# A change to a kernel

A Trainium2 kernel in Tile for eight cores. Each change is traced through the code before it is run; then its result is given, and at the end why.

## The reference

~~~python
import numpy as np
import jax
import jax.numpy as jnp
def _softmax(x, axis=-1):
    return jax.nn.softmax(x, axis=axis)
def _gelu(x):
    return jax.nn.gelu(x, approximate=True)
def _silu(x):
    return jax.nn.silu(x)
def _sigmoid(x):
    return jax.nn.sigmoid(x)
def _layernorm(x, axis=-1, eps=1e-05):
    m = jnp.mean(x, axis=axis, keepdims=True)
    v = jnp.var(x, axis=axis, keepdims=True)
    return (x - m) / jnp.sqrt(v + eps)
def _scatter_add(tgt, idx, src, axis=0):
    return tgt.at[idx].add(src)
def _segment_sum(src, seg, n):
    return jax.ops.segment_sum(src, seg, n)
kernel_name = 'mk_flamingo_gated_d1_seqx_r2_99710b'
def setup_float32(seed: int=0):
    np.random.seed(seed)
    _w = jnp.asarray
    def _rec_inputs():
        import jax
        import jax.numpy as jnp
        _rk = jax.random.key(0)
        x = -0.000125 + 0.9999 * jax.random.normal(jax.random.fold_in(_rk, 1), (4, 2048, 512), jnp.float32)
        _lenS = 2048 - jax.random.randint(jax.random.fold_in(_rk, 7), (4,), 0, max(1, 2048 // 4) + 1, jnp.int32)
        _lenS2 = 77 - jax.random.randint(jax.random.fold_in(_rk, 8), (4,), 0, max(1, 77 // 4) + 1, jnp.int32)
        _ctx_1024P = jax.random.normal(jax.random.fold_in(_rk, 11), (4, 16, 512), jnp.float32)
        _ctx_1024c = jax.random.dirichlet(jax.random.fold_in(_rk, 511), 0.3 * jnp.ones((16,), jnp.float32), (4, 77))
        _ctx_1024t = jnp.einsum('bsk,bkd->bsd', _ctx_1024c, _ctx_1024P)
        _ctx_1024t = _ctx_1024t * jax.lax.rsqrt(jnp.mean(jnp.square(_ctx_1024t)) + 1e-12) * 0.953939
        ctx_1024 = 4.13588e-05 + 0.999923 * (_ctx_1024t + 0.3 * jax.random.normal(jax.random.fold_in(_rk, 611), (4, 77, 512), jnp.float32))
        _g = jax.random.normal(jax.random.fold_in(_rk, 9001), (2, 1), jnp.float32)
        _g = jnp.sign(_g) * jnp.maximum(jnp.abs(_g), 1.0) + (_g == 0) * 1.0
        g_xattn = _g[0]
        g_ffn = _g[1]
        return (x, ctx_1024, g_xattn, g_ffn)
    x, ctx_1024, g_xattn, g_ffn = _rec_inputs()
    def _L0_xattn_setup():
        import jax, jax.numpy as jnp
        import numpy as np
        key = jax.random.key(0)
        k1, k2 = jax.random.split(key)
        hidden_states = jax.random.normal(k1, (8, 2048, 512), dtype=jnp.float32)
        visual_hidden_state = jax.random.normal(k2, (8, 512, 512), dtype=jnp.float32)
        return {'hidden_states': hidden_states, 'visual_hidden_state': visual_hidden_state}
    _L0_xattn_all = _L0_xattn_setup()
    _L0_xattn_in = {k: v for k, v in _L0_xattn_all.items() if k in ()}
    del _L0_xattn_all
    def _L0_ffn_setup():
        import jax, jax.numpy as jnp
        import numpy as np
        ALPHA = 1.0
        key = jax.random.key(0)
        ks = jax.random.split(key, 7)
        B, S, IN, OUT = (8, 4096, 512, 512)
        RANK, DDIM, UDIM = (4, 100, 50)
        return {'hidden_states': jax.random.normal(ks[0], (B, S, IN), dtype=jnp.float32), 'W': jax.random.normal(ks[1], (OUT, IN), dtype=jnp.float32) * 0.02, 'b': jax.random.normal(ks[2], (OUT,), dtype=jnp.float32) * 0.02, 'lora_down': jax.random.normal(ks[3], (RANK, DDIM), dtype=jnp.float32) * 0.1, 'lora_up': jax.random.normal(ks[4], (UDIM, RANK), dtype=jnp.float32) * 0.1, 'down_aux': jax.random.normal(ks[5], (DDIM, IN), dtype=jnp.float32) * 0.03, 'up_aux': jax.random.normal(ks[6], (OUT, UDIM), dtype=jnp.float32) * 0.03}
    _L0_ffn_all = _L0_ffn_setup()
    _L0_ffn_in = {k: v for k, v in _L0_ffn_all.items() if k in ('W', 'b', 'lora_down', 'lora_up', 'down_aux', 'up_aux')}
    del _L0_ffn_all
    return {'x': x, 'ctx_1024': ctx_1024, 'g_xattn': g_xattn, 'g_ffn': g_ffn, 'L0_ffn_W': _L0_ffn_in['W'], 'L0_ffn_b': _L0_ffn_in['b'], 'L0_ffn_lora_down': _L0_ffn_in['lora_down'], 'L0_ffn_lora_up': _L0_ffn_in['lora_up'], 'L0_ffn_down_aux': _L0_ffn_in['down_aux'], 'L0_ffn_up_aux': _L0_ffn_in['up_aux']}
def reference_float32(x, ctx_1024, g_xattn, g_ffn, L0_ffn_W, L0_ffn_b, L0_ffn_lora_down, L0_ffn_lora_up, L0_ffn_down_aux, L0_ffn_up_aux):
    import jax
    import jax.numpy as jnp
    def _L0_xattn_ref(hidden_states, visual_hidden_state):
        import jax, jax.numpy as jnp
        import numpy as np
        fusion_scores = jnp.einsum('bsd,bvd->bsv', hidden_states, visual_hidden_state)
        fusion_probs = jax.nn.softmax(fusion_scores, axis=-1)
        fusion_output = jnp.einsum('bsv,bvd->bsd', fusion_probs, visual_hidden_state)
        return fusion_output
    def _L0_ffn_ref(hidden_states, W, b, lora_down, lora_up, down_aux, up_aux):
        import jax, jax.numpy as jnp
        import numpy as np
        ALPHA = 1.0
        lilora_weight = up_aux @ (lora_up @ (lora_down @ down_aux))
        base = jnp.einsum('bsi,oi->bso', hidden_states, W) + b
        delta = jnp.einsum('bsi,oi->bso', hidden_states, lilora_weight)
        return base + ALPHA * delta
    x = x + jnp.tanh(g_xattn[0]) * _L0_xattn_ref(_layernorm(x, axis=-1), ctx_1024)
    x = x + jnp.tanh(g_ffn[0]) * _L0_ffn_ref(_layernorm(x, axis=-1), L0_ffn_W, L0_ffn_b, L0_ffn_lora_down, L0_ffn_lora_up, L0_ffn_down_aux, L0_ffn_up_aux)
    return x
_drawn_inputs = setup_float32
def setup_float32(seed=0):
    import zlib
    import numpy as np
    out = dict(_drawn_inputs(seed))
    spreads = {}
    factors = {'L0_ffn_b': 4.324,
     'L0_ffn_lora_down': 3.111,
     'L0_ffn_lora_up': 3.38,
     'L0_ffn_down_aux': 3.202,
     'L0_ffn_up_aux': 3.347}
    for name, (base, spread) in spreads.items():
        noise = np.random.default_rng([zlib.crc32(name.encode()), seed]).standard_normal(out[name].shape)
        drawn = base * np.exp(spread * noise) if base else spread * noise
        out[name] = jnp.asarray(drawn.astype(out[name].dtype))
    for name, factor in factors.items():
        out[name] = (out[name] * factor).astype(out[name].dtype)
    return out
def setup_inputs():
    return {k: jnp.asarray(v).astype(jnp.bfloat16) for k, v in setup_float32(0).items()}
def reference(**inputs):
    out = reference_float32(**{k: v.astype(jnp.float32) for k, v in inputs.items()})
    return jax.tree.map(lambda v: v.astype(jnp.bfloat16), out)
~~~

## The kernel

This version passes the check below.

~~~python
from concourse import bass, mybir
from concourse.libnrt import PhysicalAddress, get_dma_mask_from_physical, logical_to_physical_core_id
AF = mybir.ActivationFunctionType
ALU = mybir.AluOpType
BF = mybir.dt.bfloat16
F32 = mybir.dt.float32
ET = mybir.EngineType
R, T, P, D, V = 8, 8, 128, 512, 77
VE = V + 2
EPS = 1e-5
ARMS = 128
UP = 72
def input_shard_spec():
    return {
        "x": (("core_a", "core_b"), "hbm", None),
        "ctx_1024": (("core_a", "core_b"), None, None),
    }
def kernel(tc, ins, outs):
    nc = tc.nc
    with (
        tc.sbuf_pool(name="const", bufs=1) as cp,
        tc.sbuf_pool(name="work", bufs=3) as wp,
        tc.psum_pool(name="ps", bufs=1) as pp,
        tc.manual_schedule(engines={ET.PE, ET.DVE, ET.Activation, ET.SP, ET.Pool}),
        nc.allow_non_contiguous_dma(reason="50x4 factor read transposed"),
    ):
        body(nc, tc, cp, wp, pp, ins, outs)
class Planner:
    HOP = {ET.PE: 0.21, ET.Activation: 0.20, ET.DVE: 0.20, ET.Pool: 0.2}
    OWN = {ET.PE: 0.0, ET.Activation: 0.14, ET.DVE: 0.12, ET.Pool: 0.1}
    def __init__(self):
        self.ops, self.writer, self.readers = [], {}, {}
    def load(self, buf, at):
        self.ops.append(dict(eng=None, dur=0.0, fn=None, deps=set(), at=at, due=None))
        self.writer[buf] = len(self.ops) - 1
        self.readers[buf] = []
    def either(self, ac, dv, fn, r=(), w=()):
        i = len(self.ops)
        on_dve = i in ON_DVE
        self.add(ET.DVE if on_dve else ET.Activation, dv if on_dve else ac, lambda: fn(on_dve), r=r, w=w)
        self.ops[i]["alt"] = {ET.Activation: ac, ET.DVE: dv}
    def add(self, eng, dur, fn, r=(), w=(), due=None, at=0.0):
        i, deps = len(self.ops), set()
        for b in r:
            if b in self.writer:
                deps.add(self.writer[b])
        for b in w:
            if b in self.writer:
                deps.add(self.writer[b])
            deps.update(self.readers.get(b, ()))
        deps.discard(i)
        self.ops.append(dict(eng=eng, dur=dur, fn=fn, deps=deps, at=at, due=due))
        for b in r:
            self.readers.setdefault(b, []).append(i)
        for b in w:
            self.writer[b], self.readers[b] = i, []
    def hop(self, a, b):
        if a["eng"] is None:
            return 0.0
        return self.OWN[b["eng"]] if a["eng"] == b["eng"] else self.HOP[b["eng"]]
    def emit(self, order, filler):
        if not order:
            order = [i for i, o in enumerate(self.ops) if o["eng"] is not None]
        for i in order:
            filler() if i < 0 else self.ops[i]["fn"]()
ON_DVE = {24, 35, 62, 84, 111, 179, 205, 231, 244, 267}
ORDER = [
    20, -1, -1, -1, -1, -1, -1, -1, -1, -1, -1, -1, -1, -1, -1, -1, -1, -1, -1, -1, -1, 36, 21, 22, 30, 37, 38,
    -1, -1, 23, 31, 25, 24, -1, -1, -1, 34, 39, 26, 40, 27, 41, 43, 28, 35, 42, 32, 51, 29, 44, 54, 33, 45, 60,
    63, 46, 87, 89, 61, 64, 52, 88, 47, 55, 62, 57, 53, 58, 48, 113, 90, 94, 56, 71, 141, 49, 75, 92, 95, 50, 65,
    91, 93, 115, 66, 59, 76, 77, 96, 69, 72, 80, 84, 67, 97, 68, 114, 73, 81, 98, 116, 142, 74, 82, 99, 120, 70,
    245, 78, 83, 100, 118, 129, 144, 79, 85, 119, 103, 101, 145, 121, 139, 143, 117, 104, 122, 105, 86, 123, 107,
    102, 140, 108, 124, 125, 109, 111, 146, 110, 126, 106, 127, 165, 147, 130, 112, 131, 166, 128, 133, 137, 148,
    134, 167, 149, 172, 135, 132, 168, 150, 173, 136, 154, 151, 170, 138, 171, 174, 152, 193, 191, 153, 181, 175,
    169, 156, 158, 194, 192, 159, 155, 176, 195, 160, 157, 177, 196, 161, 198, 219, 197, 217, 162, 178, 163, 199,
    180, 220, 179, 221, 218, 200, 164, 201, 182, 243, 246, 222, 185, 207, 247, 248, 202, 186, 183, 223, 203, 249,
    224, 187, 244, 184, 189, 204, 225, 226, 188, 206, 205, 227, 190, 208, 228, 209, 211, 210, 229, 215, 233, 212,
    230, 250, 213, 231, 259, 214, 251, 235, 252, 234, 216, 253, 232, 241, 237, 254, 238, 255, 236, 239, 256, 240,
    258, 257, 242, 260, 261, 263, 262, 264, 267, 265, 266, 268,
]
def body(nc, tc, sp, wp, pp, ins, outs):
    x = ins["x"].rearrange("b s d -> (b s) d").rearrange("(p t) d -> p t d", p=P)
    ctx = ins["ctx_1024"].rearrange("b s d -> (b s) d")
    out = outs[0].rearrange("b s d -> (b s) d").rearrange("(r p t) d -> p r t d", r=R, p=P)
    W = ins["L0_ffn_W"].rearrange("(c p) i -> p c i", p=P)
    upa = ins["L0_ffn_up_aux"].rearrange("(c p) u -> p c u", p=P)
    def sb(shape, dt, name):
        return sp.tile(shape, dt, name=name)
    every = sb([P, T, R, D], BF, "every")
    x_sb = [sb([P, n, D], BF, f"x_sb{i}") for i, n in enumerate((1, 1, 2, 4))]
    y_sb = [sb([P, D], BF, f"y{t}") for t in range(T)]
    W_sb = [sb([P, D], BF, f"w{c}") for c in range(4)]
    C = sb([VE, D], BF, "C")
    Cc = sb([V, D], BF, "Cc")
    ident = sb([P, P], BF, "ident")
    gx = sb([P, 2], BF, "gx")
    ld = sb([4, 100], BF, "ld")
    luT = sb([4, UP], BF, "luT")
    da = sb([100, D], BF, "da")
    ua = sb([P, 4, UP], BF, "ua")
    warm = sb([P, 256], BF, "warm")
    def xt(t):
        k, o = ((0, 0), (1, 0), (2, 0), (2, 1), (3, 0), (3, 1), (3, 2), (3, 3))[t]
        return x_sb[k][:, o]
    nc.scalar.preload_act_table_set("natural_log_exp_and_others")
    nc.vector.memset(luT[:, 50:UP], 0.0)
    nc.vector.memset(ua[:, :, 50:UP], 0.0)
    nc.vector.memset(ident[:], 1.0)
    nc.vector.memset(warm[:], 0.0)
    nc.vector.memset(C[64:VE, :], 0.0)
    nc.sync.dma_start(out=Cc[:], in_=ctx)
    nc.sync.dma_start(out=x_sb[0][:], in_=x[:, 0:1])
    nc.sync.dma_start(out=ld[:], in_=ins["L0_ffn_lora_down"][:, :])
    nc.sync.dma_start(out=da[:], in_=ins["L0_ffn_down_aux"][:, :])
    nc.sync.dma_start(out=ua[:, :, 0:50], in_=upa)
    for c in range(4):
        nc.sync.dma_start(out=W_sb[c][:], in_=W[:, c])
    nc.sync.dma_start(out=x_sb[1][:], in_=x[:, 1:2])
    nc.sync.dma_start(out=C[0:V, :], in_=ctx)
    nc.sync.dma_start(out=C[V + 1 : V + 2, :], in_=ins["L0_ffn_b"][:].unsqueeze(0))
    nc.sync.dma_start(out=x_sb[2][:], in_=x[:, 2:4])
    nc.sync.dma_start(out=x_sb[3][:], in_=x[:, 4:8])
    nc.gpsimd.dma_start(out=luT[:, 0:50], in_=ins["L0_ffn_lora_up"][:, :].rearrange("u r -> r u"))
    nc.gpsimd.dma_start(out=gx[:, 0:1], in_=ins["g_xattn"][:].unsqueeze(0).to_broadcast([P, 1]))
    nc.gpsimd.dma_start(out=gx[:, 1:2], in_=ins["g_ffn"][:].unsqueeze(0).to_broadcast([P, 1]))
    nc.gpsimd.affine_select(out=ident[:], in_=ident[:], pattern=[[-1, P]], compare_op=ALU.is_equal,
                            fill=0.0, base=0, channel_multiplier=1)
    eps = sb([P, 1], F32, "eps")
    nc.vector.memset(eps[:], EPS)
    cT = sb([P, 4, VE], BF, "cT")
    nc.vector.memset(cT[:, :, V : V + 1], 1.0)
    nc.vector.memset(cT[:, :, V + 1 : VE], 0.0)
    pl = Planner()
    for buf, at in (("Cc", 2.25), ("x0", 2.8), ("ld", 2.85), ("da", 3.5), ("ua", 3.85), ("w0", 4.35), ("w1", 4.75),
                    ("w2", 5.15), ("w3", 5.55), ("x1", 5.95), ("C", 6.25), ("x2", 7.2), ("x3", 7.2), ("x4", 8.8),
                    ("x5", 8.8), ("x6", 8.8), ("x7", 8.8), ("luT", 2.95), ("gx", 4.0), ("ident", 2.6)):
        pl.load(buf, at)
    bank = [pp.tile([P, D], F32, name=f"bank{k}") for k in range(8)]
    tp = bank[6][:].bitcast(BF).rearrange("p (k c q) -> p k c q", k=2, c=4)
    mp = bank[7][:].bitcast(BF)
    warm_ps = bank[0][:, 0:P]
    def filler():
        nc.tensor.matmul(warm_ps, lhsT=warm[:, 0:P], rhs=warm[:, 0:P], start=True, stop=True)
    NB = 4
    def rot(shape, dt, name, n=NB):
        return [sb(shape, dt, f"{name}_{k}") for k in range(n)]
    xT, E, pT, u = rot([P, 4, P], BF, "xT"), rot([P, V], BF, "E"), rot([VE, P], BF, "pT"), rot([P, D], F32, "u")
    PXa = sb([P, NB, VE], BF, "PX")
    PX = [PXa[:, k] for k in range(NB)]
    mv, b6 = rot([P, 2], F32, "mv"), rot([P, 6], F32, "b6")
    ln0, rs, nb, sm, v1, ln1, r2 = (rot([P, 1], F32, n) for n in ("ln0", "rs", "nb", "sm", "v1", "ln1", "r2"))
    pj = rot([P, V], F32, "pj")
    tg = sb([P, 2], F32, "tg")
    t1, t2 = tg[:, 0:1], tg[:, 1:2]
    WT = sb([P, 4, D], BF, "WT")
    WTc = WT[:].rearrange("p i (c q) -> p i c q", c=4)
    CW = sb([VE, D], BF, "CW")
    G = sb([V, V], BF, "G")
    A = sb([100, UP], BF, "A")
    M = sb([UP, D], BF, "M")
    uT = sb([UP, 4, P], BF, "uT")
    cb6, cmv, cc = sb([V, 6], F32, "cb6"), sb([V, 2], F32, "cmv"), sb([V, D], BF, "cc")
    ge = sb([P, 2], F32, "ge")
    def cp(dve, out, in_, scale=None):
        if dve:
            nc.vector.tensor_scalar_mul(out, in_, scale) if scale is not None else nc.vector.tensor_copy(out, in_)
        else:
            nc.scalar.mul(out, in_, scale) if scale is not None else nc.scalar.copy(out, in_)
    DV, AC, PEN = ET.DVE, ET.Activation, ET.PE
    DUE0, STEP = 9.0, 2.6
    def tile_front(t):
        k, q, Sb = t % NB, t % 2, 4 + t % 2
        kk = lambda n: f"{n}{k}"
        S = bank[Sb][:, 0:V]
        def f():
            for ic in range(4):
                nc.tensor.transpose(tp[:, q, ic, :], xt(t)[:, ic * P : (ic + 1) * P], ident[:])
        pl.add(PEN, 0.22, f, r=[f"x{t}", "ident"], w=["b6"])
        pl.either(0.48, 0.335, lambda v: cp(v, xT[k][:], tp[:, q]), r=["b6"], w=[kk("xT")])
        pl.add(DV, 0.60, lambda: nc.vector.bn_stats(b6[k][:], xt(t)), r=[f"x{t}"], w=[kk("b6")])
        pl.add(DV, 0.075, lambda: nc.vector.bn_aggr(mv[k][:], b6[k][:]), r=[kk("b6")], w=[kk("mv")])
        pl.add(DV, 0.07, lambda: nc.vector.tensor_scalar_mul(PX[k][:, V : V + 1], mv[k][:, 0:1], -1.0),
               r=[kk("mv")], w=[kk("pxm")])
        pl.add(AC, 0.19, lambda: nc.scalar.activation(out=ln0[k][:], in_=mv[k][:, 1:2], func=AF.Ln, bias=eps[:]),
               r=[kk("mv")], w=[kk("ln0")])
        pl.add(AC, 0.10, lambda: nc.scalar.activation(out=rs[k][:], in_=ln0[k][:], func=AF.Exp, scale=-0.5),
               r=[kk("ln0")], w=[kk("rs")])
        def f():
            for ic in range(4):
                nc.tensor.matmul(S, lhsT=xT[k][:, ic, :], rhs=cT[:, ic, 0:V], start=ic == 0, stop=ic == 3)
        pl.add(PEN, 0.14, f, r=[kk("xT"), "cT"], w=[f"b{Sb}"])
        pl.add(DV, 0.145, lambda: nc.vector.reduce_max(out=nb[k][:], in_=S, axis=mybir.AxisListType.X, negate=True),
               r=[f"b{Sb}"], w=[kk("nb")])
        pl.add(DV, 0.07, lambda: nc.vector.tensor_mul(nb[k][:], nb[k][:], rs[k][:]),
               r=[kk("nb"), kk("rs")], w=[kk("nb")])
        pl.add(AC, 0.40, lambda: nc.scalar.activation(out=E[k][:], in_=S, func=AF.Exp, scale=rs[k][:], bias=nb[k][:],
                                                      accum_out=sm[k][:]),
               r=[f"b{Sb}", kk("nb"), kk("rs")], w=[kk("E"), kk("sm")])
        pl.add(DV, 0.075, lambda: nc.vector.reciprocal(sm[k][:], sm[k][:]), r=[kk("sm")], w=[kk("sm")])
        pl.add(DV, 0.23, lambda: nc.vector.tensor_scalar(out=PX[k][:, 0:V], in0=E[k][:], scalar1=sm[k][:],
                                                         scalar2=t1, op0=ALU.mult, op1=ALU.mult),
               r=[kk("E"), kk("sm"), "tg"], w=[kk("px")])
        pts = mp[0:VE, q * P : (q + 1) * P]
        pl.add(PEN, 0.06, lambda: nc.tensor.transpose(pts, PX[k], ident[:]),
               r=[kk("px"), kk("pxm"), "pxt", "ident"], w=["b7"])
        pl.either(0.16, 0.14, lambda v: cp(v, pT[k][:], pts), r=["b7"], w=[kk("pT")])
    def tile_back(t):
        k, q, Sb, Zb, Ub = t % NB, t % 2, 4 + t % 2, t % 2, 2 + t % 2
        kk = lambda n: f"{n}{k}"
        S, Z, U = bank[Sb][:, 0:V], bank[Zb][:], bank[Ub][:]
        H = [slice(0, 256), slice(256, 512)] if t == 0 else [slice(0, 512)]
        zb = [f"b{Zb}", f"b{Zb}h"] if t == 0 else [f"b{Zb}"]
        if t == 0:
            z_open = []
            for c in range(4):
                def f(c=c):
                    for ic in range(4):
                        nc.tensor.matmul(Z.rearrange("p (c q) -> p c q", c=4)[:, c], lhsT=xT[k][:, ic, :],
                                         rhs=WTc[:, ic, c], start=not z_open, stop=False,
                                         skip_group_check=True)
                        z_open.append(c)
                pl.add(PEN, 0.22, f, r=[kk("xT"), f"WT{c}"], w=zb)
        else:
            def f():
                for ic in range(4):
                    nc.tensor.matmul(Z, lhsT=xT[k][:, ic, :], rhs=WT[:, ic, :], start=ic == 0, stop=False)
            pl.add(PEN, 0.86, f, r=[kk("xT"), "WT0", "WT1", "WT2", "WT3"], w=[f"b{Zb}", f"b{Zb}h"])
        pl.add(PEN, 0.22, lambda: nc.tensor.matmul(U, lhsT=ident[:], rhs=xt(t), start=True, stop=False),
               r=[f"x{t}", "ident"], w=[f"b{Ub}", f"b{Ub}h"])
        pl.add(PEN, 0.04, lambda: nc.tensor.matmul(S, lhsT=pT[k][0:V, :], rhs=G[:], start=False, stop=True,
                                                   skip_group_check=True),
               r=[kk("pT"), "G"], w=[f"b{Sb}"])
        pl.add(PEN, 0.22, lambda: nc.tensor.matmul(U, lhsT=pT[k][:], rhs=C[:], start=False, stop=True),
               r=[kk("pT"), "C"], w=[f"b{Ub}"])
        for h, sl in enumerate(H):
            pl.add(PEN, 0.22 / len(H), lambda sl=sl: nc.tensor.matmul(
                Z[:, sl], lhsT=pT[k][:], rhs=CW[:, sl], start=False, stop=True, skip_group_check=t == 0),
                r=[kk("pT"), f"CW{h}"] if t == 0 else [kk("pT"), "CW0", "CW1"], w=[zb[h]])
        pl.add(DV, 0.21, lambda: nc.vector.tensor_tensor_reduce(
            out=pj[k][:], in0=PX[k][:, 0:V], in1=S, scale=2.0 / D, scalar=mv[k][:, 1:2], op0=ALU.mult, op1=ALU.add,
            accum_out=v1[k][:]), r=[kk("px"), f"b{Sb}", kk("mv")], w=[kk("v1"), kk("pj")])
        pl.add(DV, 0.07, lambda: nc.vector.tensor_scalar_max(v1[k][:], v1[k][:], 0.0), r=[kk("v1")], w=[kk("v1")])
        pl.add(AC, 0.19, lambda: nc.scalar.activation(out=ln1[k][:], in_=v1[k][:], func=AF.Ln, bias=eps[:]),
               r=[kk("v1")], w=[kk("ln1")])
        pl.add(AC, 0.10, lambda: nc.scalar.activation(out=r2[k][:], in_=ln1[k][:], func=AF.Exp, scale=-0.5),
               r=[kk("ln1")], w=[kk("r2")])
        pl.either(0.48, 0.66, lambda v: cp(v, u[k][:], U), r=[f"b{Ub}"], w=[kk("u")])
        for h, sl in enumerate(H):
            pl.add(DV, 0.12 + 0.54 / len(H), lambda sl=sl: nc.vector.scalar_tensor_tensor(
                out=y_sb[t][:, sl], in0=Z[:, sl], scalar=r2[k][:], in1=u[k][:, sl], op0=ALU.mult, op1=ALU.add),
                r=[zb[h], kk("r2"), kk("u")], w=[f"y{t}{h}"], due=DUE0 + STEP * t - (0.5 if t == 0 and h == 0 else 0))
    pl.add(DV, 0.60, lambda: nc.vector.bn_stats(cb6[:], Cc[:]), r=["Cc"], w=["cb6"])
    pl.add(DV, 0.075, lambda: nc.vector.bn_aggr(cmv[:], cb6[:]), r=["cb6"], w=["cmv"])
    pl.add(DV, 0.26, lambda: nc.vector.tensor_scalar(out=cc[:], in0=Cc[:], scalar1=cmv[:, 0:1], scalar2=None,
                                                     op0=ALU.subtract), r=["Cc", "cmv"], w=["cc"])
    cTp = mp[:, 0 : 4 * (V + 1)].rearrange("p (c v) -> p c v", c=4)
    def f():
        for ic in range(4):
            nc.tensor.transpose(cTp[:, ic, 0:V], cc[:, ic * P : (ic + 1) * P], ident[0:V, 0:V])
    pl.add(PEN, 0.13, f, r=["cc", "ident"], w=["b7"])
    pl.either(0.31, 0.225, lambda v: cp(v, cT[:, :, 0:V], cTp[:, :, 0:V]), r=["b7"],
           w=["cT"])
    pl.add(AC, 0.1, lambda: nc.scalar.activation(out=ge[:], in_=gx[:], func=AF.Exp, scale=-2.0), r=["gx"], w=["ge"])
    pl.add(DV, 0.07, lambda: nc.vector.tensor_scalar(out=ge[:], in0=ge[:], scalar1=1e30, scalar2=1.0, op0=ALU.min,
                                                     op1=ALU.add), r=["ge"], w=["ge"])
    pl.add(DV, 0.08, lambda: nc.vector.reciprocal(ge[:], ge[:]), r=["ge"], w=["ge"])
    pl.add(DV, 0.07, lambda: nc.vector.tensor_scalar(out=tg[:], in0=ge[:], scalar1=2.0, scalar2=-1.0, op0=ALU.mult,
                                                     op1=ALU.add), r=["ge"], w=["tg"])
    pl.add(DV, 0.07, lambda: nc.vector.tensor_copy(PXa[:, :, V + 1 : VE],
                                                   t2.unsqueeze(1).to_broadcast([P, NB, 1])), r=["tg"], w=["pxt"])
    A_ps = bank[5][0:100, 0:UP]
    pl.add(PEN, 0.08, lambda: nc.tensor.matmul(A_ps, lhsT=ld[:], rhs=luT[:], start=True, stop=True),
           r=["ld", "luT"], w=["b5"])
    pl.either(0.1, 0.12, lambda v: cp(v, A[:], A_ps), r=["b5"], w=["A"])
    M_ps = bank[7][0:UP, :]
    pl.add(PEN, 0.22, lambda: nc.tensor.matmul(M_ps, lhsT=A[:], rhs=da[:], start=True, stop=True),
           r=["A", "da"], w=["b7"])
    pl.either(0.48, 0.66, lambda v: cp(v, M[:], M_ps), r=["b7"], w=["M"])
    uT_ps = bank[5][0:UP, 0:256].bitcast(BF).rearrange("p (c q) -> p c q", c=4)
    def f():
        for c in range(4):
            nc.tensor.transpose(uT_ps[:, c, :], ua[:, c, :], ident[:])
    pl.add(PEN, 0.22, f, r=["ua", "ident"], w=["b5"])
    pl.either(0.48, 0.335, lambda v: cp(v, uT[:], uT_ps), r=["b5"], w=["uT"])
    tile_front(0)
    for c, b in enumerate((2, 3, 1, 5)):
        wps = bank[b][:].rearrange("p (i q) -> p i q", i=4)
        def f(c=c, wps=wps):
            for ic in range(4):
                nc.tensor.matmul(wps[:, ic, :], lhsT=W_sb[c][:, ic * P : (ic + 1) * P], rhs=ident[:],
                                 start=ic == 0, stop=False, skip_group_check=True)
        pl.add(PEN, 0.22, f, r=[f"w{c}", "ident"], w=[f"b{b}", f"b{b}h"])
        def f(c=c, wps=wps):
            for ic in range(4):
                nc.tensor.matmul(wps[:, ic, :], lhsT=M[:, ic * P : (ic + 1) * P], rhs=uT[:, c, :],
                                 start=False, stop=True, skip_group_check=True)
        pl.add(PEN, 0.22, f, r=["M", "uT"], w=[f"b{b}", f"b{b}h"])
        pl.either(0.57, 0.66, lambda v, c=c, wps=wps: cp(v, WTc[:, :, c], wps, t2),
                  r=[f"b{b}", f"b{b}h", "tg"], w=[f"WT{c}"])
    G_ps = bank[0][0:V, 0:V]
    def f():
        for ic in range(4):
            nc.tensor.matmul(G_ps, lhsT=cT[:, ic, 0:V], rhs=cT[:, ic, 0:V], start=ic == 0, stop=ic == 3)
    pl.add(PEN, 0.14, f, r=["cT"], w=["b0"])
    pl.either(0.12, 0.14, lambda v: cp(v, G[:], G_ps, 0.5), r=["b0"], w=["G"])
    CW_ps = bank[3][0:VE, :]
    CW_v = CW_ps.rearrange("p (c q) -> p c q", c=4)
    cw_open = []
    for c in range(4):
        def f(c=c):
            for ic in range(4):
                nc.tensor.matmul(CW_v[:, c], lhsT=cT[:, ic, :], rhs=WTc[:, ic, c], start=not cw_open,
                                 stop=ic == 3, skip_group_check=True)
                cw_open.append(c)
        pl.add(PEN, 0.22, f, r=["cT", f"WT{c}"], w=["b3" if c < 2 else "b3h"])
    for h in range(2):
        sl = slice(256 * h, 256 * h + 256)
        pl.either(0.27, 0.335, lambda v, sl=sl: cp(v, CW[:, sl], CW_ps[:, sl]), r=[("b3", "b3h")[h]], w=[f"CW{h}"])
    for t in range(T):
        if t:
            tile_front(t)
        tile_back(t)
    pl.emit(ORDER, filler)
    gather(nc, tc, every, y_sb, out)
def pieces():
    near, far, half = (1, 4), (4, 8), (slice(0, 256), slice(256, 512))
    todo = [(t, h, [near, far]) for t in range(2) for h in half]
    todo += [(2, h, [(1, 8)]) for h in half] + [(t, slice(0, D), [(1, 8)]) for t in range(3, T)]
    k, res = 0, []
    for t, cols, groups in todo:
        res.append((t, cols, [(a, b, k + i) for i, (a, b) in enumerate(groups)]))
        k += len(groups)
    return k, res
def gather(nc, tc, every, y_sb, out):
    n_sems, todo = pieces()
    with tc.collective(replica_groups=[list(range(R))], shared_outs=[every[:]], sems=n_sems) as cc_:
        for arm in tc.SwitchCoreId([ET.Pool, ET.SP], n=ARMS):
            rank = arm.logical % R
            def phys(r):
                return logical_to_physical_core_id(arm.logical - rank + r, arm.node_id_4, trn_type="TRN2")
            root = phys(0)
            if rank == 0:
                cc_.wait_entry_barrier(synchronizes=[every[:]])
                for t, cols, groups in todo:
                    nc.sync.dma_start(out=out[:, 0, t, cols], in_=y_sb[t][:, cols])
                    for a, b, k in groups:
                        n = sum(bin(get_dma_mask_from_physical(phys(r), root)).count("1") for r in range(a, b))
                        cc_.wait_inc(cc_.sems[k], n, acquire=[every[:, t, a:b, cols]])
                        nc.sync.dma_start(out=out[:, a:b, t, cols], in_=every[:, t, a:b, cols])
            else:
                pa = PhysicalAddress.from_phys(root, node_id=arm.node_id_4)
                mask = get_dma_mask_from_physical(phys(rank), root)
                for t, cols, groups in todo:
                    k = next(k for a, b, k in groups if a <= rank < b)
                    cc_.remote_dma(
                        every[:, t, rank, cols], y_sb[t][:, cols], remote_sem=cc_.sems[k],
                        pid=pa.pnc, routing_id=pa.rid, dma_engine_mask=mask,
                    )
~~~

## The check

Each version is built for the chip and then run in the instruction-level simulator with its race detector on. The run must end, and the outputs must be finite and agree with the reference within bounds. A version can fail by a data race, a semaphore race, a deadlock, NaN or inf, wrong values, a read of memory that it has not written, or a refusal by the build. The simulator fills memory that was never written with NaN and refuses most reads of bytes that still belong to an earlier tile. Tile gives a tile its slot at its first write; tiles of one tag take their slots in the order in which the code first writes them, while other ready work may be reordered; a deadlock over slots is found when the kernel is built.

## Change 1, to the kernel above

~~~diff
--- before.py
+++ after.py
@@ -10,6 +10,9 @@
 EPS = 1e-5
 ARMS = 128
 UP = 72
+SPLIT = 5
+Z0 = (0, 0)
+CWB = (3, 3)
 def input_shard_spec():
     return {
         "x": (("core_a", "core_b"), "hbm", None),
@@ -63,19 +66,19 @@
             order = [i for i, o in enumerate(self.ops) if o["eng"] is not None]
         for i in order:
             filler() if i < 0 else self.ops[i]["fn"]()
-ON_DVE = {24, 35, 62, 84, 111, 179, 205, 231, 244, 267}
+ON_DVE = {24, 35, 50, 53, 218, 267}
 ORDER = [
     20, -1, -1, -1, -1, -1, -1, -1, -1, -1, -1, -1, -1, -1, -1, -1, -1, -1, -1, -1, -1, 36, 21, 22, 30, 37, 38,
-    -1, -1, 23, 31, 25, 24, -1, -1, -1, 34, 39, 26, 40, 27, 41, 43, 28, 35, 42, 32, 51, 29, 44, 54, 33, 45, 60,
-    63, 46, 87, 89, 61, 64, 52, 88, 47, 55, 62, 57, 53, 58, 48, 113, 90, 94, 56, 71, 141, 49, 75, 92, 95, 50, 65,
-    91, 93, 115, 66, 59, 76, 77, 96, 69, 72, 80, 84, 67, 97, 68, 114, 73, 81, 98, 116, 142, 74, 82, 99, 120, 70,
-    245, 78, 83, 100, 118, 129, 144, 79, 85, 119, 103, 101, 145, 121, 139, 143, 117, 104, 122, 105, 86, 123, 107,
-    102, 140, 108, 124, 125, 109, 111, 146, 110, 126, 106, 127, 165, 147, 130, 112, 131, 166, 128, 133, 137, 148,
-    134, 167, 149, 172, 135, 132, 168, 150, 173, 136, 154, 151, 170, 138, 171, 174, 152, 193, 191, 153, 181, 175,
-    169, 156, 158, 194, 192, 159, 155, 176, 195, 160, 157, 177, 196, 161, 198, 219, 197, 217, 162, 178, 163, 199,
-    180, 220, 179, 221, 218, 200, 164, 201, 182, 243, 246, 222, 185, 207, 247, 248, 202, 186, 183, 223, 203, 249,
-    224, 187, 244, 184, 189, 204, 225, 226, 188, 206, 205, 227, 190, 208, 228, 209, 211, 210, 229, 215, 233, 212,
-    230, 250, 213, 231, 259, 214, 251, 235, 252, 234, 216, 253, 232, 241, 237, 254, 238, 255, 236, 239, 256, 240,
+    -1, -1, 23, 31, 25, 24, -1, -1, -1, 34, 39, 26, 40, 27, 41, 43, 28, 35, 42, 32, 57, 29, 44, 51, 33, 45, 60,
+    63, 46, 87, 89, 58, 64, 61, 88, 47, 52, 90, 48, 54, 62, 91, 55, 53, 49, 113, 92, 94, 115, 56, 71, 75, 93, 95,
+    59, 72, 116, 50, 117, 65, 96, 118, 219, 76, 66, 97, 67, 80, 119, 68, 114, 98, 81, 77, 141, 69, 73, 82, 120,
+    99, 70, 74, 142, 121, 83, 78, 245, 84, 100, 79, 139, 144, 103, 122, 85, 101, 145, 129, 123, 86, 104, 105, 140,
+    107, 102, 124, 143, 108, 111, 125, 167, 109, 106, 110, 126, 168, 155, 112, 127, 146, 170, 165, 171, 130, 169,
+    131, 147, 166, 133, 148, 128, 220, 134, 149, 221, 193, 135, 137, 132, 150, 194, 191, 151, 136, 195, 172, 222,
+    181, 192, 138, 152, 223, 154, 153, 173, 196, 174, 197, 175, 156, 157, 159, 217, 176, 160, 163, 158, 177, 218,
+    198, 161, 178, 246, 207, 199, 162, 247, 179, 243, 200, 248, 164, 183, 201, 182, 244, 180, 185, 202, 186, 249,
+    203, 189, 204, 224, 187, 184, 205, 188, 225, 233, 226, 208, 209, 190, 227, 206, 215, 211, 228, 212, 229, 213,
+    250, 230, 214, 210, 251, 231, 259, 252, 235, 216, 253, 234, 232, 241, 237, 254, 238, 255, 239, 236, 240, 256,
     258, 257, 242, 260, 261, 263, 262, 264, 267, 265, 266, 268,
 ]
 def body(nc, tc, sp, wp, pp, ins, outs):
@@ -209,33 +212,33 @@
         kk = lambda n: f"{n}{k}"
         S, Z, U = bank[Sb][:, 0:V], bank[Zb][:], bank[Ub][:]
         H = [slice(0, 256), slice(256, 512)] if t == 0 else [slice(0, 512)]
-        zb = [f"b{Zb}", f"b{Zb}h"] if t == 0 else [f"b{Zb}"]
+        zk = Z0 if t == 0 else (Zb,)
         if t == 0:
-            z_open = []
+            z_open = set()
             for c in range(4):
                 def f(c=c):
                     for ic in range(4):
-                        nc.tensor.matmul(Z.rearrange("p (c q) -> p c q", c=4)[:, c], lhsT=xT[k][:, ic, :],
-                                         rhs=WTc[:, ic, c], start=not z_open, stop=False,
+                        nc.tensor.matmul(bank[Z0[c // 2]][:, c * P : (c + 1) * P], lhsT=xT[k][:, ic, :],
+                                         rhs=WTc[:, ic, c], start=c // 2 not in z_open, stop=False,
                                          skip_group_check=True)
-                        z_open.append(c)
-                pl.add(PEN, 0.22, f, r=[kk("xT"), f"WT{c}"], w=zb)
+                        z_open.add(c // 2)
+                pl.add(PEN, 0.22, f, r=[kk("xT"), f"WT{c}"], w=[f"b{Z0[c // 2]}"])
         else:
             def f():
                 for ic in range(4):
                     nc.tensor.matmul(Z, lhsT=xT[k][:, ic, :], rhs=WT[:, ic, :], start=ic == 0, stop=False)
-            pl.add(PEN, 0.86, f, r=[kk("xT"), "WT0", "WT1", "WT2", "WT3"], w=[f"b{Zb}", f"b{Zb}h"])
+            pl.add(PEN, 0.86, f, r=[kk("xT"), "WT0", "WT1", "WT2", "WT3"], w=[f"b{Zb}"])
         pl.add(PEN, 0.22, lambda: nc.tensor.matmul(U, lhsT=ident[:], rhs=xt(t), start=True, stop=False),
-               r=[f"x{t}", "ident"], w=[f"b{Ub}", f"b{Ub}h"])
+               r=[f"x{t}", "ident"], w=[f"b{Ub}"])
         pl.add(PEN, 0.04, lambda: nc.tensor.matmul(S, lhsT=pT[k][0:V, :], rhs=G[:], start=False, stop=True,
                                                    skip_group_check=True),
                r=[kk("pT"), "G"], w=[f"b{Sb}"])
         pl.add(PEN, 0.22, lambda: nc.tensor.matmul(U, lhsT=pT[k][:], rhs=C[:], start=False, stop=True),
                r=[kk("pT"), "C"], w=[f"b{Ub}"])
         for h, sl in enumerate(H):
-            pl.add(PEN, 0.22 / len(H), lambda sl=sl: nc.tensor.matmul(
-                Z[:, sl], lhsT=pT[k][:], rhs=CW[:, sl], start=False, stop=True, skip_group_check=t == 0),
-                r=[kk("pT"), f"CW{h}"] if t == 0 else [kk("pT"), "CW0", "CW1"], w=[zb[h]])
+            pl.add(PEN, 0.22 / len(H), lambda h=h, sl=sl: nc.tensor.matmul(
+                bank[zk[h]][:, sl], lhsT=pT[k][:], rhs=CW[:, sl], start=False, stop=True, skip_group_check=t == 0),
+                r=[kk("pT"), f"CW{h}"] if t == 0 else [kk("pT"), "CW0", "CW1"], w=[f"b{zk[h]}"])
         pl.add(DV, 0.21, lambda: nc.vector.tensor_tensor_reduce(
             out=pj[k][:], in0=PX[k][:, 0:V], in1=S, scale=2.0 / D, scalar=mv[k][:, 1:2], op0=ALU.mult, op1=ALU.add,
             accum_out=v1[k][:]), r=[kk("px"), f"b{Sb}", kk("mv")], w=[kk("v1"), kk("pj")])
@@ -246,9 +249,9 @@
                r=[kk("ln1")], w=[kk("r2")])
         pl.either(0.48, 0.66, lambda v: cp(v, u[k][:], U), r=[f"b{Ub}"], w=[kk("u")])
         for h, sl in enumerate(H):
-            pl.add(DV, 0.12 + 0.54 / len(H), lambda sl=sl: nc.vector.scalar_tensor_tensor(
-                out=y_sb[t][:, sl], in0=Z[:, sl], scalar=r2[k][:], in1=u[k][:, sl], op0=ALU.mult, op1=ALU.add),
-                r=[zb[h], kk("r2"), kk("u")], w=[f"y{t}{h}"], due=DUE0 + STEP * t - (0.5 if t == 0 and h == 0 else 0))
+            pl.add(DV, 0.12 + 0.54 / len(H), lambda h=h, sl=sl: nc.vector.scalar_tensor_tensor(
+                out=y_sb[t][:, sl], in0=bank[zk[h]][:, sl], scalar=r2[k][:], in1=u[k][:, sl], op0=ALU.mult, op1=ALU.add),
+                r=[f"b{zk[h]}", kk("r2"), kk("u")], w=[f"y{t}{h}"], due=DUE0 + STEP * t - (0.5 if t == 0 and h == 0 else 0))
     pl.add(DV, 0.60, lambda: nc.vector.bn_stats(cb6[:], Cc[:]), r=["Cc"], w=["cb6"])
     pl.add(DV, 0.075, lambda: nc.vector.bn_aggr(cmv[:], cb6[:]), r=["cb6"], w=["cmv"])
     pl.add(DV, 0.26, lambda: nc.vector.tensor_scalar(out=cc[:], in0=Cc[:], scalar1=cmv[:, 0:1], scalar2=None,
@@ -289,33 +292,32 @@
             for ic in range(4):
                 nc.tensor.matmul(wps[:, ic, :], lhsT=W_sb[c][:, ic * P : (ic + 1) * P], rhs=ident[:],
                                  start=ic == 0, stop=False, skip_group_check=True)
-        pl.add(PEN, 0.22, f, r=[f"w{c}", "ident"], w=[f"b{b}", f"b{b}h"])
+        pl.add(PEN, 0.22, f, r=[f"w{c}", "ident"], w=[f"b{b}"])
         def f(c=c, wps=wps):
             for ic in range(4):
                 nc.tensor.matmul(wps[:, ic, :], lhsT=M[:, ic * P : (ic + 1) * P], rhs=uT[:, c, :],
                                  start=False, stop=True, skip_group_check=True)
-        pl.add(PEN, 0.22, f, r=["M", "uT"], w=[f"b{b}", f"b{b}h"])
+        pl.add(PEN, 0.22, f, r=["M", "uT"], w=[f"b{b}"])
         pl.either(0.57, 0.66, lambda v, c=c, wps=wps: cp(v, WTc[:, :, c], wps, t2),
-                  r=[f"b{b}", f"b{b}h", "tg"], w=[f"WT{c}"])
+                  r=[f"b{b}", "tg"], w=[f"WT{c}"])
     G_ps = bank[0][0:V, 0:V]
     def f():
         for ic in range(4):
             nc.tensor.matmul(G_ps, lhsT=cT[:, ic, 0:V], rhs=cT[:, ic, 0:V], start=ic == 0, stop=ic == 3)
     pl.add(PEN, 0.14, f, r=["cT"], w=["b0"])
     pl.either(0.12, 0.14, lambda v: cp(v, G[:], G_ps, 0.5), r=["b0"], w=["G"])
-    CW_ps = bank[3][0:VE, :]
-    CW_v = CW_ps.rearrange("p (c q) -> p c q", c=4)
-    cw_open = []
+    cw_open = set()
     for c in range(4):
         def f(c=c):
             for ic in range(4):
-                nc.tensor.matmul(CW_v[:, c], lhsT=cT[:, ic, :], rhs=WTc[:, ic, c], start=not cw_open,
-                                 stop=ic == 3, skip_group_check=True)
-                cw_open.append(c)
-        pl.add(PEN, 0.22, f, r=["cT", f"WT{c}"], w=["b3" if c < 2 else "b3h"])
+                nc.tensor.matmul(bank[CWB[c // 2]][0:VE, c * P : (c + 1) * P], lhsT=cT[:, ic, :],
+                                 rhs=WTc[:, ic, c], start=CWB[c // 2] not in cw_open, stop=ic == 3,
+                                 skip_group_check=True)
+                cw_open.add(CWB[c // 2])
+        pl.add(PEN, 0.22, f, r=["cT", f"WT{c}"], w=[f"b{CWB[c // 2]}"])
     for h in range(2):
         sl = slice(256 * h, 256 * h + 256)
-        pl.either(0.27, 0.335, lambda v, sl=sl: cp(v, CW[:, sl], CW_ps[:, sl]), r=[("b3", "b3h")[h]], w=[f"CW{h}"])
+        pl.either(0.27, 0.335, lambda v, h=h, sl=sl: cp(v, CW[:, sl], bank[CWB[h]][0:VE, sl]), r=[f"b{CWB[h]}"], w=[f"CW{h}"])
     for t in range(T):
         if t:
             tile_front(t)
@@ -324,8 +326,8 @@
     gather(nc, tc, every, y_sb, out)
 def pieces():
     near, far, half = (1, 4), (4, 8), (slice(0, 256), slice(256, 512))
-    todo = [(t, h, [near, far]) for t in range(2) for h in half]
-    todo += [(2, h, [(1, 8)]) for h in half] + [(t, slice(0, D), [(1, 8)]) for t in range(3, T)]
+    todo = [(0, h, [near, far]) for h in half] + [(t, h, [(1, 8)]) for t in range(1, SPLIT) for h in half]
+    todo += [(t, slice(0, D), [(1, 8)]) for t in range(SPLIT, T)]
     k, res = 0, []
     for t, cols, groups in todo:
         res.append((t, cols, [(a, b, k + i) for i, (a, b) in enumerate(groups)]))
~~~

### Trace

1. The hunks in order.
 - New constants `SPLIT = 5`, `Z0 = (0, 0)`, `CWB = (3, 3)`.
 - `ON_DVE` and `ORDER` are replaced: engine choice of the `either` copies, and the emission order.
 - `tile_back`: tile 0's Z goes to `bank[Z0[c // 2]]`, both entries being bank 0. `z_open` becomes a set keyed by `c // 2`. The planner names `b0h` etc. disappear.
 - Tile 0's CW matmul and `scalar_tensor_tensor` use `bank[zk[h]]`, bank 0 for both halves.
 - W preparation: planner names only. Banks stay 2, 3, 1, 5.
 - CW: `bank[CWB[c // 2]]`, bank 3 for both halves, with `cw_open` keyed by the bank number.
 - `pieces`: tile 0 has near and far groups; tiles 1 to 4 go in halves with one group (1, 8); tiles 5 to 7 go whole.

2. Numbering the ops, needed for `ORDER`. Loads are 0..19. Cc work is 20..24, gates 25..29, A/M/uT 30..35. `tile_front(0)` is 36..50, W preparation 51..62, G 63..64, CW matmuls 65..68 and copies 69, 70. `tile_back(0)` has Z matmuls 71..74, U 75, S 76, U 77, CW-into-Z 78 and 79, reduce 80, then 81..83, u copy 84, outputs 85 and 86. Front 1 is 87..101, back 1 is 102..112, front 2 starts at 113, back 2 at 128, and so on in steps of 26. Back 7 ends at 268, which is the last entry of `ORDER`.

3. `ON_DVE = {24, 35, 50, 53, 218, 267}`. These are the cT copy, uT copy, pT0 copy, WT0 copy, xT of tile 6 and u of tile 7. Each was built by `pl.either`, so the set changes only the engine. `cp` has a VectorE and a ScalarE form for each, with SBUF destinations and one PSUM source. Legal; closed.

4. Does the new `ORDER` put a read before its write, or overwrite a rotating buffer early? The far-forward ops are the risk.
 - 219 (`bn_stats` of tile 6, `b6[2]`) follows 115 and 116, which write and read tile 2's copy.
 - 220 (`mv[2]`) follows 133, tile 2's last reader of `mv[2]`: "133, 148, 128, 220".
 - 221 rewrites the column V of `PX[2]` after the transpose 126 has read it.
 - 245 follows 142, and 246 follows 159.
 - 155 starts U of tile 3 in bank 3 after 111 has copied tile 1's U out.
 - 181 follows 137, 207 follows 163, and 233 follows 189.
 No misplaced use among these.

5. Early banks. Bank 5 holds A, uT, W chunk 3 and S1: 35 precedes 60, and 62 precedes 94. Bank 3 holds W chunk 1, CW and U1: 56 precedes 65, and 69 and 70 precede 103. Bank 2: 53 precedes 75. Bank 0: 64 precedes 71. Tile tracks accesses and generates the waits from emission order, so the lost `h` names affect only `Planner` bookkeeping; `emit` uses `ORDER` and no `deps`. Closed.

6. The CW accumulation. `start=CWB[c // 2] not in cw_open` with `CWB = (3, 3)`. First trip c=0, ic=0: 3 is absent, start True; then 3 is added. c=0, ic=1: False. At c=2, ic=0, `CWB[1]` is 3, already present, so False. Emission order 65, 66, 67, 68 keeps c=0 first. One bit clear for the bank; chunks 1 to 3 find clear bits, overwrite on ic=0 and add afterwards. Partitions are 0..78 throughout. Closed.

7. The Z accumulation of tile 0. The line is `start=c // 2 not in z_open`, followed by `z_open.add(c // 2)`. The key is the half index, not the bank. By emission:
 - 71 (c=0): ic=0 start True, key 0 added; columns 0..127 accumulate four products.
 - 72 (c=1): key 0 present, all False; columns 128..255 overwrite, then accumulate.
 - 73 (c=2): key 1 is absent, so ic=0 has start True, on `bank[Z0[1]]`, bank 0 again, columns 256..383.
 - 74 (c=3): False throughout.
 Does the second start harm columns 0..255? The Trainium skill, under PSUM, says a matmul with `first_mm` clears the written bits of the whole 2 KiB bank over the quadrants written, leaving the data. All 128 partitions are written, so after 73's first matmul the bits of columns 0..255 are clear, while their sums are intact.

8. Is anything added to columns 0..255 after that clear? Op 78 is `nc.tensor.matmul(bank[zk[h]][:, sl], lhsT=pT[k][:], rhs=CW[:, sl], start=False, ...)` with h=0, columns 0..255. Its place in `ORDER`: "69, 73, 82, 120, 99, 70, 74, 142, 121, 83, 78". It comes after 73. If 78 had preceded 73, the sum would have been complete, but it could not: it follows on the same TensorE stream, whose matmuls run in program order. With bits clear and start False, 78 overwrites. The `xT @ WT` part for columns 0..255 is lost, and only `pT @ CW` remains.
 For h=1, op 79 finds columns 256..511 with bits set by 73 and 74, so it adds correctly.

9. Does the loss reach the output? Op 85 computes `y_sb[0][:, 0:256] = Z * r2 + u` after 78. The lost term is x times W plus the LoRA product, scaled by `t2`. Estimate: `ld @ da` has spread about sqrt(100)·0.31·0.096 = 0.30; times `lora_up` (0.34, rank 4) gives 0.20; times `up_aux` (0.10, 50 terms) gives 0.14 per weight. Over 512 inputs that is about 3.2 per output, and `tanh` of a gate of magnitude at least 1 keeps at least 0.76 of it. An error of that size in 256 columns of one token in eight, on every core, is not rounding. The values stay finite, since the bank holds written data.

10. Does a check meet this first? `skip_group_check=True` stands on the Z chunk matmuls and, for t=0, on 78 and 79, so the group check is switched off there. The skill says that a cleared group yields wrong numbers and no error. The matmuls all come from one engine and one row tile (`xT` and `pT` start at partition 0), so no bank collision follows between them.

11. The other tiles. For t≥1, `zk = (Zb,)`, h is only 0, and `start=ic == 0` opens the bank once over 512 columns. 102 and 106 for tile 1 in bank 1 accumulate normally. S keeps its original flags: 76 adds nothing to a foreign group in bank 4, and 80 reads after it. Closed.

12. `pieces`: tile 0 gives 2·2 = 4 semaphores, tiles 1..4 give 8, tiles 5..7 give 3, total 15. The old sum was 8 + 2 + 5 = 15. Sender and root both read the same `todo`; for (1, 8) rank 7 satisfies `a <= rank < b`, and `n` sums ranks 1..7. Each k serves one piece and one wait. Slices such as `every[:, t, 1:8, 0:256]` stay inside eight ranks. Closed.

13. Weighing. Ordering, banks, slots and semaphores close. One fault is certain on every schedule, because TensorE order is fixed by `ORDER`: the second start on bank 0 turns the CW addition for columns 0..255 of tile 0 into an overwrite. The forecast is a run that ends, with finite but wrong output in token slot t=0, first half, for every core.

Verdict before the run: it gives wrong values (chance of passing: 3 in 100).

### Result

The version gave wrong values.

~~~text
AssertionError: relative error 1.688573e-01 > 2e-2
assert 0.1688572689074152 < 0.02
~~~

## Trying a fix

Steps 7 to 9 found this fault: op 73 opens bank 0 a second time, so op 78 overwrites columns 0 to 255 of tile 0. The message's relative error 0.1688 against the bound 2e-2 fits the `xT @ WT` part missing there. Keying `z_open` by bank, as `cw_open` is, supplies the single opening.

~~~diff
--- before.py
+++ after.py
@@ -220,7 +220,7 @@
                     for ic in range(4):
                         nc.tensor.matmul(bank[Z0[c // 2]][:, c * P : (c + 1) * P], lhsT=xT[k][:, ic, :],
-                                         rhs=WTc[:, ic, c], start=c // 2 not in z_open, stop=False,
+                                         rhs=WTc[:, ic, c], start=Z0[c // 2] not in z_open, stop=False,
                                          skip_group_check=True)
-                        z_open.add(c // 2)
+                        z_open.add(Z0[c // 2])
                 pl.add(PEN, 0.22, f, r=[kk("xT"), f"WT{c}"], w=[f"b{Z0[c // 2]}"])
         else:
~~~

With `Z0 = (0, 0)` only the first matmul of op 71 starts bank 0. Chunks 1 to 3 find clear bits, overwrite once and then add, and ops 78 and 79 add to complete sums. No tile, semaphore or order entry changes. What remains is a second fault hidden behind the wrong values, such as a misplaced entry in the long new `ORDER`; the run reached the comparison of values, which makes that less likely. Chance of passing: 93 in 100.

The patched version passed the check.

The run confirms that one start of bank 0 brings the values within the bound; it shows nothing about a chip, as the patched version was not run on one. The patch cures the fault: op 78 now adds to columns 0 to 255. It adds no ordering and gives up nothing of the change. `cw_open` is already keyed by bank, so it needs no mending. The new `ORDER` was tested only together with the rest.

## Why change 1 failed

The deciding rule is in the Trainium skill's PSUM page: a `first_mm` matmul clears the written bits, not the data, over the whole 2 KiB bank in the quadrants it writes, and a later matmul without it overwrites where a bit is clear. Before the change, `start=not z_open` kept one record for the whole bank. A chip would be harmed too: that page gives this as measured on trn2, with no error raised. No chip run is shown.

The trace in hindsight. The forecast was right, and steps 7 and 8 decided it. The result settles step 10's question whether a check would come first: the run reached the comparison. As the patched version differs only in the key and passed, it also supports the closures of steps 3 to 6, 11 and 12. Step 9's size of the error was an estimate; the run bears out only that it is far above the bound.

To carry over. When an accumulation is split over a table of PSUM banks, key the "already started" record by what one start clears, the bank in the quadrants written, not by the piece. Here the pieces that share a bank write the same partitions, so the bank alone is enough as the key. If two table entries name one bank, look for a later `start=False` matmul that still has to add to the first piece.
